# A change to a kernel

A Trainium2 kernel in Tile. Each change is traced through the code before it is run; then its result is given, and at the end why.

## The kernel

This version passes the check below. Parts that the changes do not touch are left out, as marked.

~~~python
from contextlib import ExitStack, nullcontext
import concourse.bass as bass
import concourse.tile as tile
from concourse import mybir
from concourse._compat import with_exitstack
from concourse.masks import make_identity
F32 = mybir.dt.float32
F32R = mybir.dt.float32r
F16 = mybir.dt.float16
I32 = mybir.dt.int32
U32 = mybir.dt.uint32
AF = mybir.ActivationFunctionType
ALU = mybir.AluOpType
AX = mybir.AxisListType
PSUM = bass.MemoryType.PSUM
DRAM = bass.MemoryType.DRAM
P = 128
T = 2048
H = 512
NT = T // P
NG = T // 512
HC = H // P
NE = 32
NI = 256
TOPK = 4
NP_MAX = (T * TOPK - NE * (P + 1)) // (2 * P) + NE
NS_MAX = NE
NP_STATIC = 27
NS_STATIC = 27
NB = 2 * NP_MAX + NS_MAX
N_NEAR = 2
EXP_ZERO = -110.0
def run(gen):
    for _ in gen:
# ... lines 35 to 41 stand in the diff
        while done < (k + 1) * n_side / n_main:
            if next(side, "end") == "end":
# ... lines 44 to 49 stand in the diff
    const = ctx.enter_context(tc.tile_pool(name="const", bufs=1))
    dram = ctx.enter_context(tc.tile_pool(name="dram", bufs=1, space=DRAM))
    ps = ctx.enter_context(tc.tile_pool(name="ps", bufs=4, space=PSUM))
    apool = ctx.enter_context(tc.tile_pool(name="apool", bufs=1))
    def wk(name):
        return ps.tile([P, 512], F32, tag="wk", name=name)
    def acc(name):
        return ps.tile([P, 512], F32, tag="acc", name=name)
    def mm3(o, lhs, rhs, start, stop):
        nc.tensor.matmul(o, lhs[0], rhs[0], start=start, stop=False)
        nc.tensor.matmul(o, lhs[0], rhs[1], start=False, stop=False)
        nc.tensor.matmul(o, lhs[1], rhs[0], start=False, stop=stop)
    def lo_of(o, x, hi):
        nc.vector.tensor_tensor(o, x, hi.bitcast(F32), ALU.subtract)
    ident = const.tile([P, P], F32, name="ident")
# ... lines 65 to 71 stand in the diff
    dist = const.tile([P, NT], F32, name="dist")
    nc.vector.tensor_copy(dist, dist_i)
    def column(name, src):
        t = const.tile([P, HC], F32, name=name)
        with nc.allow_non_contiguous_dma(reason="a vector by partition"):
            nc.scalar.dma_start(t, src.rearrange("(c p) -> p c", p=P))
        return t
    def row(pool, name, src, n=H):
# ... lines 80 to 82 left out
    h_d = dram.tile([T, H], F32, name="h_d")
    y_d = dram.tile([NB * P, H], F32, name="y_d")
    A = [apool.tile([P, H], F32, name=f"A{i}") for i in range(NT)]
    rs0 = const.tile([P, NT], F32, name="rs0")
    nb0 = const.tile([P, NT], F32, name="nb0")
    def rstd(pool, var, eps, name):
        n = var.shape[1]
        ve = pool.tile([P, n], F32, tag="ve", name=f"ve_{name}")
        nc.vector.tensor_scalar_add(ve, var, eps)
        r = pool.tile([P, n], F32, tag="rstd", name=f"rstd_{name}")
        nc.gpsimd.tensor_tensor(r, ve, mhalf[:, :n], ALU.pow)
        return r
    def neg_mul(o, m, r):
        nc.vector.scalar_tensor_tensor(o, m, -1.0, r, ALU.mult, ALU.mult)
    def stats(pool, mv, x):
        st = pool.tile([P, 6], F32, tag="st", name="st")
        nc.vector.bn_stats(st, x)
        nc.vector.bn_aggr(mv, st)
    rt = ctx.enter_context(tc.tile_pool(name="rt", bufs=1))
    oh = [rt.tile([P, 4, TOPK, NE], F16, name=f"oh{g}") for g in range(NG)]
    wj = [rt.tile([P, 4, TOPK], F32, name=f"wj{g}") for g in range(NG)]
    mask = rt.tile([P, NT, NE], F16, name="mask")
    slot_i = rt.tile([P, NT * TOPK], I32, name="slot_i")
# ... lines 106 to 141 stand in the diff
            n2s.append(x1)
            yield
        r2 = rstd(sm, mv2[:, :n, 1], 1e-12, f"c{key}")
        nb2 = sm.tile([P, n], F32, tag="nb2", name=f"nb2_{key}")
        neg_mul(nb2, mv2[:, :n, 0], r2)
        for t in range(n):
            nc.scalar.activation(
# ... lines 149 to 184 stand in the diff
        EB = row(w2, "EB", a["ffn_e_bias"], NE)
        cg = column("cg", a["attn_cm_g"])
# ... lines 187 to 236 stand in the diff
        def prep_a(g, xts):
            n2s = []
            yield from ln_steps(xts, n2s, g, slice(4 * g, 4 * g + 4))
            mix = []
            for c in range(HC):
                pt = wk(f"ptm{g}_{c}")
                for t in range(4):
                    nc.tensor.transpose(
                        pt[:, t * P : (t + 1) * P], n2s[t][:, c * P : (c + 1) * P], ident)
                cs = slice(c, c + 1)
                u = p2.tile([P, 513], F32, tag="tsc", name=f"u{g}_{c}", bufs=3)
                nc.scalar.activation(u[:, 1:512], pt[:, 0:511], AF.Identity, bias=b2[:, cs], scale=k1[:, cs])
                if g == 0:
                    nc.gpsimd.tensor_copy(u[:, 0:1], k0[:, cs])
                else:
                    nc.scalar.activation(u[:, 0:1], prevn[c], AF.Identity, bias=b2[:, cs], scale=k1[:, cs])
                last = const.tile([P, 1], F32, tag=f"lastn{c}", name=f"lastn{g}_{c}", bufs=2)
                nc.scalar.copy(last, pt[:, 511:512])
                prevn[c] = last
                nc.vector.scalar_tensor_tensor(u[:, 0:512], pt, k2[:, cs], u[:, 0:512], ALU.mult, ALU.add)
                mix.append(split(u[:, 0:512], f"m{g}_{c}"))
                yield
            for t in range(4):
                s = slice(t * P, (t + 1) * P)
                pr = wk(f"pr{g}_{t}")
                for c in range(HC):
                    mm3(pr, (mix[c][0][:, s], mix[c][1][:, s]), (wr[0][:, c, :], wr[1][:, c, :]),
                        c == 0, c == HC - 1)
# ... lines 265 to 271 stand in the diff
                xt = load_x(i)
                h0 = p2.tile([P, 513], F32, tag="tsc", name=f"h0_{i}", bufs=3)[:, :H]
                nc.scalar.activation(h0, xt, AF.Identity, bias=nb0[:, i : i + 1], scale=rs0[:, i : i + 1])
                nc.vector.tensor_tensor(A[i], A[i], W2, ALU.mult)
                x2 = p2.tile([P, H], F32, tag="nat", name=f"x2_{i}", bufs=8)
                nc.vector.tensor_tensor(x2, A[i], h0, ALU.add)
                stats(sm, mv[:, t, :], x2)
                nc.gpsimd.tensor_tensor(A[i], x2, xt, ALU.add)
# ... lines 280 to 286 stand in the diff
                nc.vector.scalar_tensor_tensor(x3, x3, r3[:, t : t + 1], B3, ALU.mult, ALU.add)
                stats(sm, mv4[:, t, :], x3)
                yield
            r4 = rstd(sm, mv4[:, :, 1], 1e-12, f"e{g}")
            nb4 = sm.tile([P, 4], F32, tag="nb4", name=f"nb4_{g}")
            neg_mul(nb4, mv4[:, :, 0], r4)
            for t in range(4):
                nc.scalar.activation(x3s[t], x3s[t], AF.Identity,
                                     bias=nb4[:, t : t + 1], scale=r4[:, t : t + 1])
            yield
            xc = []
            for c in range(HC):
                pt = wk(f"ptc{g}_{c}")
# ... lines 300 to 302 left out
                x = p2.tile([P, 513], F32, tag="tsc", name=f"xcf{g}_{c}", bufs=3)
# ... lines 304 to 308 left out
                    nc.gpsimd.memset(x[:, 0:1], 0.0)
                else:
                    nc.gpsimd.tensor_copy(x[:, 0:1], prevc[c])
                prevc[c] = last
# ... lines 313 to 363 stand in the diff
                    raw[:, 0, :].rearrange("p (c n) -> p c n", c=HC),
                    w_up[:, s].rearrange("(c p) n -> p c n", p=P))
            if ic >= 0:
                nc.sync.dma_start(raw[:, 1, :], w_down[ic * P : (ic + 1) * P, :])
            u = slice(0 if ic + 1 < n_ic else 1, 2 if ic >= 0 else 1)
            nc.scalar.copy(hi[:, u, :], raw[:, u, :])
            lo_of(lo[:, u, :], raw[:, u, :], hi[:, u, :])
            ws[ic] = hi, lo
        def up(ic):
            hi, lo = ws[ic - 1]
            pk = wk(f"{name}pk{ic}")
            for c in range(HC):
# ... lines 376 to 387 stand in the diff
            hi, lo = ws.pop(ic)
            kh, kl = ks.pop(ic)
            for t in range(4):
                q = slice(t * P, (t + 1) * P)
                mm3(accs[t], (kh[:, q], kl[:, q]), (hi[:, 1, :], lo[:, 1, :]), ic == 0, ic == n_ic - 1)
        load(-1)
        load(0)
        up(0)
        for ic in range(n_ic):
            if ic + 1 < n_ic:
                up(ic + 1)
# ... lines 399 to 405 stand in the diff
                            compare_op=ALU.is_gt, fill=0.0)
    iota_e = w2.tile([P, NE], F32, name="iota_e")
    ie_i = w2.tile([P, NE], I32, name="ie_i")
    nc.gpsimd.iota(ie_i, pattern=[[1, NE]], base=0, channel_multiplier=0)
    nc.vector.tensor_copy(iota_e, ie_i)
    def cmix(g):
        xc = xcs.pop(g)
        rcs = []
        for t in range(4):
            s = slice(1 + t * P, 1 + (t + 1) * P)
            pr = wk(f"prc{g}_{t}")
            for c in range(HC):
                mm3(pr, (xc[c][0][:, s], xc[c][1][:, s]), (wcr[0][:, c, :], wcr[1][:, c, :]),
                    c == 0, c == HC - 1)
            rc = p2.tile([P, H], F32, tag="rc", name=f"rc{g}_{t}", bufs=4)
            nc.scalar.activation(rc, pr, AF.Sigmoid)
            rcs.append(rc)
# ... lines 423 to 436 stand in the diff
        nb5 = sm.tile([P, 4], F32, tag="nb5", name=f"nb5_{g}")
        neg_mul(nb5, mv[:, :, 0], r5)
        yield
        hs = []
        for t in range(4):
            i = 4 * g + t
            h = p2.tile([P, H], F32, tag="nat", name=f"hn{i}", bufs=8)
# ... lines 444 to 448 left out
        for c in range(HC):
            pt = wk(f"ptg{g}_{c}")
            for t in range(4):
                nc.tensor.transpose(pt[:, t * P : (t + 1) * P], hs[t][:, c * P : (c + 1) * P], ident)
            hT = p2.tile([P, 513], F32, tag="tsc", name=f"hT{g}_{c}", bufs=3)
# ... lines 454 to 456 left out
        lg = p2.tile([P, 513], F32, tag="tsc", name=f"lg{g}", bufs=3)[:NE, :H]
# ... lines 458 to 510 left out
        pr = p2.tile([P, H], F32, tag="nat", name=f"rpr{g}", bufs=8).rearrange("p (t j e) -> p t j e", t=4, j=TOPK)
# ... lines 512 to 518 left out
        V.tensor_scalar(sw, sw, 2.5, None, ALU.mult)
        V.tensor_tensor(wj[g], wj[g], sw.unsqueeze(2).to_broadcast([P, 4, TOPK]), ALU.mult)
        with nc.allow_low_precision(reason="zeros and ones"):
            V.tensor_reduce(mask[:, 4 * g : 4 * g + 4, :], oht.rearrange("p t j e -> p t e j"), AX.X, ALU.add)
# ... lines 523 to 558 stand in the diff
    nc.gpsimd.affine_select(before, before, pattern=[[1, P]], base=0, channel_multiplier=-1,
                            compare_op=ALU.is_gt, fill=0.0)
    ones16 = rp.tile([P, P], F16, name="ones16")
    nc.gpsimd.memset(ones16, 1.0)
    tmp_i = rp.tile([P, P], I32, name="tmp_i")
    iota_q = rp.tile([P, P], F16, name="iota_q")
# ... lines 565 to 568 left out
    tokf = rp.tile([P, NT], F32, name="tokf")
    nc.vector.tensor_copy(tokf, tok_ii)
    k_i = rp.tile([P, NT], I32, name="k_i")
    nc.gpsimd.iota(k_i, pattern=[[P, NT]], base=0, channel_multiplier=0)
    kf = rp.tile([P, NT], F32, name="kf")
# ... lines 574 to 592 stand in the diff
        nps = rp.tile([P, 2, NE], F32, name="nps")
        V.tensor_reduce(nps[:, 1, :], ge, AX.X, ALU.add)
        V.tensor_reduce(nps[:, 0, :], ge.rearrange("p e (k o) -> p e k o", o=2)[:, :, :, 1], AX.X, ALU.add)
        V.scalar_tensor_tensor(nps[:, 1, :], nps[:, 0, :], -2.0, nps[:, 1, :], ALU.mult, ALU.add)
# ... lines 597 to 616 left out
        lim = rp.tile([P, NE], F32, name="lim")
        V.tensor_scalar(lim, nps[:, 0, :], 2.0 * P, None, ALU.mult)
        st = rp.tile([P, 2, NE], F32, name="start")
        V.tensor_tensor(st, ends, nps, ALU.subtract)
        V.tensor_scalar(st[:, 0, :], st[:, 0, :], 2.0 * P, None, ALU.mult)
        V.tensor_scalar(st[:, 1, :], st[:, 1, :], float(P), float(2 * NP_MAX * P), ALU.mult, ALU.add)
        V.tensor_tensor(st[:, 1, :], st[:, 1, :], st[:, 0, :], ALU.subtract)
        V.tensor_tensor(st[:, 1, :], st[:, 1, :], lim, ALU.subtract)
# ... lines 625 to 679 stand in the diff
    def gather_x(pool, b):
        xg = pool.tile([P, H], F32, tag="xg", name=f"xg{b}", bufs=4)
        nc.gpsimd.indirect_dma_start(
            out=xg, out_offset=None, in_=h_d[:, :],
            in_offset=bass.IndirectOffsetOnAxis(ap=tok_i[:, b : b + 1], axis=0))
# ... lines 685 to 692 left out
    def split_w(pool, w, perm, key):
        h = pool.tile([P, 2 * H], F32R, tag="ewh", name=f"ewh{key}", bufs=4)
        l = pool.tile([P, 2 * H], F32R, tag="ewl", name=f"ewl{key}", bufs=4)
        hv, lv = perm(h), perm(l)
        nc.scalar.copy(hv, w)
        lo_of(lv, w, hv)
        return h, l
    def relu2(pool, pu, n, key):
# ... lines 701 to 709 stand in the diff
        py = wk(f"py{b}")
        for s in range(2):
            qs = slice(q[s], q[s] + P)
            ws = slice(s * H, (s + 1) * H)
# ... lines 714 to 717 left out
    def pair(pool, p):
        key = f"p{p}"
        wu, wd = expert_weights(pool, p, key)
        xv = [gather_x(pool, 2 * p + u) for u in range(2)]
# ... lines 722 to 725 left out
        xh = pool.tile([P, 2 * H], F32R, tag="exh", name=f"exh{key}")
        xl = pool.tile([P, 2 * H], F32R, tag="exl", name=f"exl{key}")
# ... lines 728 to 749 left out
    def single(pool, n):
        key = f"s{n}"
        b = 2 * NP_MAX + n
        wu, wd = expert_weights(pool, P + n, key)
        xv = gather_x(pool, b)
        yield
        wds = split_w(pool, wd.rearrange("p s n -> p (s n)"), lambda w: w, f"d{key}")
# ... lines 757 to 763 stand in the diff
        uv = wu.rearrange("p c (i s) -> p c s i", s=2)
        for s in range(2):
            for c in range(4):
                nc.tensor.matmul(pu[:, s * P : (s + 1) * P], uv[:, c, s, :], xT[:, c * P : (c + 1) * P],
                                 start=c == 0, stop=c == 3)
        k = relu2(pool, pu, 2 * P, key)
# ... lines 770 to 785 stand in the diff
            if n < NP_STATIC:
# ... lines 787 to 807 stand in the diff
                nc.vector.scalar_tensor_tensor(
                    A[i], yg, wj[g][:, t, j : j + 1], A[i], ALU.mult, ALU.add)
# ... lines 810 to 820 stand in the diff
_NAMES = [
    "attn_x", "attn_ln1_g", "attn_ln1_b", "attn_ln2_g", "attn_ln2_b", "attn_tm_g", "attn_tm_b",
    "attn_time_decay", "attn_time_first", "attn_Wv", "attn_Wr", "attn_Wo", "attn_bo", "attn_cm_g",
    "attn_cm_b", "attn_Wck", "attn_Wcv", "attn_Wcr", "ffn_gate_w", "ffn_e_bias", "ffn_Wu", "ffn_Wd",
# ... lines 825 to 841 left out
~~~

## The check

Each version is built for the chip and then run in the instruction-level simulator with its race detector on. The run must end, and the outputs must be finite and agree with the reference within bounds. A version can fail by a data race, a semaphore race, a deadlock, NaN or inf, wrong values, a read of memory that it has not written, or a refusal by the build. The simulator fills memory that was never written with NaN and refuses most reads of bytes that still belong to an earlier tile. Tile gives a tile its slot at its first write; tiles of one tag take their slots in the order in which the code first writes them, while other ready work may be reordered; a deadlock over slots is found when the kernel is built.

## Change 1, to the kernel above

~~~diff
--- before.py
+++ after.py
@@ -35,7 +35,8 @@
         pass
 def chain(*gens):
     for gen in gens:
-        yield from gen
+        for _ in gen:
+            yield
 def weave(main, n_main, side, n_side):
     done = 0
     for k, _ in enumerate(main):
@@ -44,6 +45,13 @@
                 break
             done += 1
     run(side)
+def place(main, side, plan):
+    for n in plan:
+        for _ in range(n):
+            next(side, None)
+        next(main, None)
+    run(side)
+PLAN = (2, 0, 1, 5, 0, 3, 4, 4, 1, 1, 1)
 @with_exitstack
 def fused_kernel(ctx, tc, a, out):
     nc = tc.nc
@@ -65,7 +73,7 @@
     make_identity(nc, ident)
     ones = const.tile([P, P], F32, name="ones")
     nc.gpsimd.memset(ones, 1.0)
-    mhalf = const.tile([P, 4], F32, name="mhalf")
+    mhalf = const.tile([P, 8], F32, name="mhalf")
     nc.gpsimd.memset(mhalf, -0.5)
     dist_i = const.tile([P, NT], I32, name="dist_i")
     nc.gpsimd.iota(dist_i, pattern=[[-P, NT]], base=T - 1, channel_multiplier=-1)
@@ -106,36 +114,38 @@
     tok_i = rt.tile([P, NB], I32, name="tok_i")
     eb_i = rt.tile([1, 2 * P], I32, name="eb_i")
     over_i = rt.tile([1, 1], I32, name="over_i")
+    ff = ctx.enter_context(tc.tile_pool(name="ff", bufs=2))
     p2ctx = ctx.enter_context(ExitStack())
     w2 = p2ctx.enter_context(tc.tile_pool(name="w2", bufs=1))
     p2 = p2ctx.enter_context(tc.tile_pool(name="p2", bufs=2))
-    sm = p2ctx.enter_context(tc.tile_pool(name="sm", bufs=2))
+    sm = sm_ = p2ctx.enter_context(tc.tile_pool(name="sm", bufs=2))
     def load_x(i, tag="xt", bufs=5):
         xt = p2.tile([P, H], F32, tag=tag, name=f"{tag}{i}", bufs=bufs)
         nc.sync.dma_start(xt, a["attn_x"][0, i * P : (i + 1) * P, :])
         return xt
-    def ln_steps(xts, n2s, key, save=None):
+    def ln_steps(xts, n2s, key, save=None, sm=None, nat=("nat", 8)):
         n = len(xts)
-        mv = sm.tile([P, 4, 2], F32, tag="mv", name=f"mv0_{key}")
+        sm = sm or sm_
+        mv = sm.tile([P, 4, 2], F32, tag="mv", name=f"mv0_{key}", bufs=4)
         for t in range(n):
             stats(sm, mv[:, t, :], xts[t])
             if t % 2:
                 yield
         mean, var = mv[:, :n, 0], mv[:, :n, 1]
-        r = rstd(sm, var, 1e-5, f"a{key}")
+        ve = sm.tile([P, 2, n], F32, tag="ve2", name=f"ve2_{key}")
+        nc.vector.tensor_scalar_add(ve[:, 0, :], var, 1e-5)
+        nc.vector.scalar_tensor_tensor(ve[:, 1, :], ve[:, 0, :], 1e-12, var, ALU.mult, ALU.add)
+        rs = sm.tile([P, 2, n], F32, tag="rs2", name=f"rs2_{key}")
+        nc.gpsimd.tensor_tensor(rs.rearrange("p u n -> p (u n)"), ve.rearrange("p u n -> p (u n)"),
+                                mhalf[:, : 2 * n], ALU.pow)
+        s1 = rs[:, 1, :]
         if save is not None:
-            nc.vector.tensor_copy(rs0[:, save], r)
-            neg_mul(nb0[:, save], mean, r)
-        v1 = sm.tile([P, n], F32, tag="v1", name=f"v1_{key}")
-        nc.vector.tensor_tensor(v1, var, r, ALU.mult)
-        nc.vector.tensor_tensor(v1, v1, r, ALU.mult)
-        r1 = rstd(sm, v1, 1e-12, f"b{key}")
-        s1 = sm.tile([P, n], F32, tag="s1", name=f"s1_{key}")
-        nc.vector.tensor_tensor(s1, r, r1, ALU.mult)
-        yield
-        mv2 = sm.tile([P, 4, 2], F32, tag="mv", name=f"mv1_{key}")
+            nc.vector.tensor_copy(rs0[:, save], rs[:, 0, :])
+            neg_mul(nb0[:, save], mean, rs[:, 0, :])
+        yield
+        mv2 = sm.tile([P, 4, 2], F32, tag="mv", name=f"mv1_{key}", bufs=4)
         for t in range(n):
-            x1 = p2.tile([P, H], F32, tag="nat", name=f"x1_{key}_{t}", bufs=8)
+            x1 = p2.tile([P, H], F32, tag=nat[0], name=f"x1_{key}_{t}", bufs=nat[1])
             nc.vector.scalar_tensor_tensor(x1, xts[t], mv[:, t, 0:1], G1, ALU.subtract, ALU.mult)
             nc.vector.scalar_tensor_tensor(x1, x1, s1[:, t : t + 1], B1, ALU.mult, ALU.add)
             stats(sm, mv2[:, t, :], x1)
@@ -149,36 +159,102 @@
                 n2s[t], n2s[t], AF.Identity, bias=nb2[:, t : t + 1], scale=r2[:, t : t + 1])
         yield
     def split(src, key):
-        h = p2.tile([P, 513], F32R, tag="xh", name=f"xh{key}", bufs=8)
-        nc.scalar.copy(h[:, : src.shape[1]], src)
-        l = p2.tile([P, 513], F32R, tag="xl", name=f"xl{key}", bufs=8)
-        lo_of(l[:, : src.shape[1]], src, h[:, : src.shape[1]])
+        n = src.shape[1]
+        h = ff.tile([P, 513], F32R, tag="xh", name=f"xh{key}", bufs=8)
+        nc.scalar.copy(h[:, :n], src)
+        l = ff.tile([P, 513], F32R, tag="xl", name=f"xl{key}", bufs=8)
+        lo_of(l[:, :n], src, h[:, :n])
         return h, l
     with ExitStack() as w1ctx:
         w1 = w1ctx.enter_context(tc.tile_pool(name="w1", bufs=1))
+        smf = w1ctx.enter_context(tc.tile_pool(name="smf", bufs=2))
         td1 = w1.tile([1, H], F32, name="td1")
         nc.sync.dma_start(td1, a["attn_time_decay"].rearrange("(o h) -> o h", o=1))
-        xnear = []
-        for i in range(NT - N_NEAR, NT):
-            xnear.append(w1.tile([P, H], F32, name=f"xnear{i}"))
-            nc.sync.dma_start(xnear[-1], a["attn_x"][0, i * P : (i + 1) * P, :])
-        x0s = [load_x(i) for i in range(4)]
+        xnear = [load_x(i) for i in range(NT - 2, NT)]
         G1 = row(w2, "G1", a["attn_ln1_g"])
         B1 = row(w2, "B1", a["attn_ln1_b"])
+        wv_raw = []
+        for u in range(2):
+            wv_raw.append(ff.tile([P, 2, H], F32, tag="fraw", name=f"wv_raw{u}"))
+            nc.sync.dma_start(
+                wv_raw[u], a["attn_Wv"][2 * u * P : 2 * (u + 1) * P, :].rearrange("(c p) n -> p c n", p=P))
         TD = row(w1, "TD", a["attn_time_decay"])
         g2 = column("g2", a["attn_tm_g"])
         b2 = column("b2", a["attn_tm_b"])
         tf = column("tf", a["attn_time_first"])
-        wg = w1.tile([P, HC, H], F32, name="wg")
-        nc.sync.dma_start(wg, a["attn_Wv"].rearrange("(c p) n -> p c n", p=P))
-        def split_w(name, src):
+        x0s = [load_x(i) for i in range(3)]
+        def split_w(name, src, eng):
             hi, lo = [w2.tile([P, HC, H], F32R, name=f"{name}_{x}") for x in ("hi", "lo")]
             for c in range(HC):
                 raw = p2.tile([P, H], F32, tag="nat", name=f"{name}raw{c}", bufs=8)
                 nc.sync.dma_start(raw, src[c * P : (c + 1) * P, :])
                 nc.scalar.copy(hi[:, c, :], raw)
-                lo_of(lo[:, c, :], raw, hi[:, c, :])
+                eng.tensor_tensor(lo[:, c, :], raw, hi[:, c, :].bitcast(F32), ALU.subtract)
             return hi, lo
+        k0 = const.tile([P, HC], F32, name="k0")
+        k1 = const.tile([P, HC], F32, name="k1")
+        k2 = const.tile([P, HC], F32, name="k2")
+        nc.vector.tensor_tensor(k0, tf, b2, ALU.mult)
+        nc.vector.tensor_scalar(k1, tf, -1.0, 1.0, ALU.mult, ALU.add)
+        nc.vector.tensor_tensor(k1, k1, g2, ALU.mult)
+        nc.vector.tensor_tensor(k2, tf, g2, ALU.mult)
+        tdmax = w1.tile([1, 1], F32, name="tdmax")
+        nc.vector.reduce_max(tdmax, td1, axis=AX.X)
+        far = w1.tile([1, 1], I32, name="far")
+        nc.vector.tensor_scalar(far, tdmax, EXP_ZERO / (N_NEAR * P), None, ALU.is_ge)
+        vm = const.tile([P, HC], F32, name="vm")
+        nc.gpsimd.memset(vm, 0.0)
+        wv = []
+        for u in range(2):
+            hi = ff.tile([P, 2, H], F32R, tag="fhi", name=f"wv_hi{u}")
+            nc.scalar.copy(hi, wv_raw[u])
+            lo = ff.tile([P, 2, H], F32R, tag="flo", name=f"wv_lo{u}")
+            lo_of(lo, wv_raw[u], hi)
+            wv.append((hi, lo))
+        def decayed(n2s, i0, decs):
+            for u in range(2):
+                nc.scalar.activation(decs[u], TD, AF.Exp, scale=dist[:, i0 + u : i0 + u + 1])
+            xs = []
+            for b in range(2):
+                pt = wk(f"ptv{i0}_{b}")
+                x = p2.tile([P, 513], F32, tag="tsc", name=f"xv{i0}_{b}", bufs=3)
+                for c in range(2):
+                    for u in range(2):
+                        o = c * 2 * P + u * P
+                        nc.tensor.transpose(pt[:, o : o + P], n2s[u][:, (2 * b + c) * P : (2 * b + c + 1) * P], ident)
+                    k = 2 * b + c
+                    o = slice(c * 2 * P, (c + 1) * 2 * P)
+                    nc.scalar.activation(x[:, o], pt[:, o], AF.Identity, bias=b2[:, k : k + 1], scale=g2[:, k : k + 1])
+                xs.append(split(x[:, 0:512], f"v{i0}_{b}"))
+            for u in range(2):
+                pv = acc(f"v{i0 + u}")
+                for c in range(HC):
+                    o = slice(c % 2 * 2 * P + u * P, c % 2 * 2 * P + (u + 1) * P)
+                    mm3(pv, [x[:, o] for x in xs[c // 2]], [w[:, c % 2, :] for w in wv[c // 2]], c == 0, c == HC - 1)
+                nc.vector.tensor_tensor(decs[u], pv, decs[u], ALU.mult)
+            ps_ = wk(f"vsum{i0}")
+            for hc in range(HC):
+                for u in range(2):
+                    nc.tensor.matmul(ps_[:, hc : hc + 1], decs[u][:, hc * P : (hc + 1) * P], ones[:, 0:1],
+                                     start=u == 0, stop=u == 1)
+            nc.vector.tensor_tensor(vm, vm, ps_[:, :HC], ALU.add)
+        n2s = []
+        near_ln = ln_steps(xnear, n2s, "near")
+        next(near_ln)
+        far_v = nc.values_load(far, min_val=0, max_val=1)
+        with tc.If(far_v > 0):
+            for i in range(0, NT - N_NEAR, 2):
+                n2f, xf, decs = [], [], []
+                for u in range(2):
+                    xf.append(ff.tile([P, H], F32, tag="fkh", name=f"xf{i + u}"))
+                    nc.sync.dma_start(xf[u], a["attn_x"][0, (i + u) * P : (i + u + 1) * P, :])
+                    decs.append(ff.tile([P, H], F32, tag="fkl", name=f"decf{i + u}"))
+                run(ln_steps(xf, n2f, f"f{i}", sm=smf, nat=("rc", 4)))
+                decayed(n2f, i, decs)
+        run(near_ln)
+        wr = split_w("wr", a["attn_Wr"], nc.vector)
+        x0s.append(load_x(3))
+        warm = const.tile([P, 1], F32, name="warm")
         BO = row(w1, "BO", a["attn_bo"])
         G3 = row(w2, "G3", a["attn_ln2_g"])
         B3 = row(w2, "B3", a["attn_ln2_b"])
@@ -187,50 +263,6 @@
         cb = column("cb", a["attn_cm_b"])
         gw = w2.tile([P, HC, NE], F32, name="gw")
         nc.scalar.dma_start(gw, a["ffn_gate_w"].rearrange("(c p) e -> p c e", p=P))
-        Dacc = w1.tile([P, H], F32, name="Dacc")
-        nc.gpsimd.memset(Dacc, 0.0)
-        Ms = w1.tile([P, HC, H], F32, name="Ms")
-        nc.gpsimd.memset(Ms, 0.0)
-        k0 = const.tile([P, HC], F32, name="k0")
-        k1 = const.tile([P, HC], F32, name="k1")
-        k2 = const.tile([P, HC], F32, name="k2")
-        nc.vector.tensor_tensor(k0, tf, b2, ALU.mult)
-        nc.vector.tensor_scalar(k1, tf, -1.0, 1.0, ALU.mult, ALU.add)
-        nc.vector.tensor_tensor(k1, k1, g2, ALU.mult)
-        nc.vector.tensor_tensor(k2, tf, g2, ALU.mult)
-        def decayed(M, n2, i, start, stop):
-            d = p2.tile([P, H], F32, tag="nat", name=f"dec{i}", bufs=8)
-            nc.scalar.activation(d, TD, AF.Exp, scale=dist[:, i : i + 1])
-            nc.vector.tensor_tensor(Dacc, Dacc, d, ALU.add)
-            dh, dl = split(d, f"d{i}")
-            nh, nl = split(n2, f"n{i}")
-            for c in range(HC):
-                s = slice(c * P, (c + 1) * P)
-                mm3(M[c], (nh[:, s], nl[:, s]), (dh[:, :H], dl[:, :H]), start, stop)
-        tdmax = w1.tile([1, 1], F32, name="tdmax")
-        nc.vector.reduce_max(tdmax, td1, axis=AX.X)
-        far = w1.tile([1, 1], I32, name="far")
-        nc.vector.tensor_scalar(far, tdmax, EXP_ZERO / (N_NEAR * P), None, ALU.is_ge)
-        far_v = nc.values_load(far, min_val=0, max_val=1)
-        with tc.If(far_v > 0):
-            M2 = [acc(f"M2_{c}") for c in range(HC)]
-            n_far = NT - N_NEAR
-            for i in range(0, n_far, 2):
-                xf = []
-                for k in (i, i + 1):
-                    xf.append(load_x(k, "nat", 8))
-                n2s = []
-                run(ln_steps(xf, n2s, f"f{i}"))
-                for k in (0, 1):
-                    decayed(M2, n2s[k], i + k, i + k == 0, i + k == n_far - 1)
-            for c in range(HC):
-                nc.vector.tensor_tensor(Ms[:, c, :], Ms[:, c, :], M2[c], ALU.add)
-        n2s = []
-        run(ln_steps(xnear, n2s, "near"))
-        M = [acc(f"M{c}") for c in range(HC)]
-        for k in range(N_NEAR):
-            decayed(M, n2s[k], NT - N_NEAR + k, k == 0, k == N_NEAR - 1)
-        wr = split_w("wr", a["attn_Wr"])
         prevn = [None] * HC
         prevc = [None] * HC
         xcs = {}
@@ -265,7 +297,7 @@
                 nc.scalar.activation(A[4 * g + t], pr, AF.Sigmoid)
                 yield
         def prep_b(g):
-            mv = sm.tile([P, 4, 2], F32, tag="mv", name=f"mv3_{g}")
+            mv = sm.tile([P, 4, 2], F32, tag="mv", name=f"mv3_{g}", bufs=4)
             x3s = []
             for t in range(4):
                 i = 4 * g + t
@@ -280,7 +312,7 @@
                 x3s.append(x2)
                 yield
             r3 = rstd(sm, mv[:, :, 1], 1e-12, f"d{g}")
-            mv4 = sm.tile([P, 4, 2], F32, tag="mv", name=f"mv4_{g}")
+            mv4 = sm.tile([P, 4, 2], F32, tag="mv", name=f"mv4_{g}", bufs=4)
             for t in range(4):
                 x3 = x3s[t]
                 nc.vector.scalar_tensor_tensor(x3, x3, mv[:, t, 0:1], G3, ALU.subtract, ALU.mult)
@@ -313,51 +345,30 @@
                 xc.append(split(x, f"c{g}_{c}"))
                 yield
             xcs[g] = xc
-        run(prep_a(0, x0s))
-        for c in range(HC):
-            nc.vector.tensor_tensor(Ms[:, c, :], Ms[:, c, :], M[c], ALU.add)
-        bwp = wk("bwp")
-        for hc in range(HC):
-            for c in range(HC):
-                nc.tensor.matmul(
-                    bwp[:, hc : hc + 1], wg[:, c, hc * P : (hc + 1) * P], b2[:, c : c + 1],
-                    start=c == 0, stop=c == HC - 1,
-                )
-        bw = const.tile([P, HC], F32, name="bw")
-        nc.vector.tensor_copy(bw, bwp[:, :HC])
-        pd = wk("pd")
-        for hc in range(HC):
-            nc.tensor.matmul(pd[:, hc : hc + 1], Dacc[:, hc * P : (hc + 1) * P], ones[:, 0:1],
-                             start=True, stop=True)
-        for c in range(HC):
-            nc.vector.scalar_tensor_tensor(
-                Ms[:, c, :], Ms[:, c, :], g2[:, c : c + 1], wg[:, c, :], ALU.mult, ALU.mult)
-        pv = wk("pv")
-        for hc in range(HC):
-            for c in range(HC):
-                nc.tensor.matmul(
-                    pv[:, hc : hc + 1], Ms[:, c, hc * P : (hc + 1) * P], ones[:, 0:1],
-                    start=c == 0, stop=c == HC - 1)
-        vm = w1.tile([P, HC], F32, name="vm")
-        nc.vector.tensor_tensor(vm, bw, pd[:, :HC], ALU.mult)
-        nc.vector.tensor_tensor(vm, vm, pv[:, :HC], ALU.add)
+        decayed(n2s, NT - N_NEAR,
+                [p2.tile([P, H], F32, tag="nat", name=f"decn{u}", bufs=8) for u in range(2)])
+        nc.scalar.activation(warm, mhalf[:, 0:1], AF.Sigmoid)
+        first = prep_a(0, x0s)
+        for _ in range(12):
+            next(first)
         pw = wk("pw")
         for c in range(HC):
             wo = p2.tile([P, H], F32, tag="nat", name=f"wo{c}", bufs=8)
             nc.sync.dma_start(wo, a["attn_Wo"][c * P : (c + 1) * P, :])
             vb = w1.tile([P, P], F32, tag="vb", name=f"vb{c}", bufs=2)
-            nc.vector.tensor_scalar(vb, ones, vm[:, c : c + 1], None, ALU.mult)
+            nc.scalar.mul(vb, ones, vm[:, c : c + 1])
             nc.tensor.matmul(pw, vb, wo, start=c == 0, stop=c == HC - 1)
         W2 = const.tile([P, H], F32, name="W2")
         nc.vector.tensor_tensor(W2, pw, BO, ALU.add)
-        wcr = split_w("wcr", a["attn_Wcr"])
+        run(first)
+        wcr = split_w("wcr", a["attn_Wcr"], nc.gpsimd)
         run(prep_b(0))
-    def ffn(pool, name, n_ic, w_up, w_down, rhs, accs):
+    def ffn(name, n_ic, w_up, w_down, rhs, accs):
         ws, ks = {}, {}
         def load(ic):
-            raw = pool.tile([P, 2, H], F32, tag="fraw", name=f"{name}raw{ic}")
-            hi = pool.tile([P, 2, H], F32R, tag="fhi", name=f"{name}hi{ic}")
-            lo = pool.tile([P, 2, H], F32R, tag="flo", name=f"{name}lo{ic}")
+            raw = ff.tile([P, 2, H], F32, tag="fraw", name=f"{name}raw{ic}")
+            hi = ff.tile([P, 2, H], F32R, tag="fhi", name=f"{name}hi{ic}")
+            lo = ff.tile([P, 2, H], F32R, tag="flo", name=f"{name}lo{ic}")
             if ic + 1 < n_ic:
                 s = slice((ic + 1) * P, (ic + 2) * P)
                 nc.sync.dma_start(
@@ -376,12 +387,12 @@
                 q = slice(c * P, (c + 1) * P)
                 mm3(pk, (hi[:, 0, q], lo[:, 0, q]), (rhs[c][0][:, 0:512], rhs[c][1][:, 0:512]),
                     c == 0, c == HC - 1)
-            r = pool.tile([P, H], F32, tag="fr", name=f"{name}r{ic}")
+            r = ff.tile([P, H], F32, tag="fr", name=f"{name}r{ic}")
             nc.scalar.activation(r, pk, AF.Relu)
             nc.scalar.activation(r, r, AF.Square)
-            kh = pool.tile([P, H], F32R, tag="fkh", name=f"{name}kh{ic}")
+            kh = ff.tile([P, H], F32R, tag="fkh", name=f"{name}kh{ic}")
             nc.vector.tensor_copy(kh, r)
-            kl = pool.tile([P, H], F32R, tag="fkl", name=f"{name}kl{ic}")
+            kl = ff.tile([P, H], F32R, tag="fkl", name=f"{name}kl{ic}")
             lo_of(kl, r, kh)
             ks[ic] = kh, kl
         def down(ic):
@@ -399,7 +410,6 @@
                 load(ic + 1)
             down(ic)
             yield
-    p3 = p2ctx.enter_context(tc.tile_pool(name="p3", bufs=2))
     lt = w2.tile([P, 4, 4], F32, name="lt")
     nc.gpsimd.memset(lt, 1.0)
     nc.gpsimd.affine_select(lt, lt, pattern=[[1, 4], [-1, 4]], base=0, channel_multiplier=0,
@@ -423,14 +433,14 @@
             if t % 2:
                 yield
         vc = [acc(f"vc{g}_{t}") for t in range(4)]
-        yield from ffn(p3, f"c{g}_", 16, a["attn_Wck"], a["attn_Wcv"], xc, vc)
+        yield from ffn(f"c{g}_", 16, a["attn_Wck"], a["attn_Wcv"], xc, vc)
         for t in range(4):
             i = 4 * g + t
             nc.vector.tensor_tensor(rcs[t], rcs[t], vc[t], ALU.mult)
             nc.vector.tensor_tensor(A[i], A[i], rcs[t], ALU.add)
     def route(g):
         V = nc.vector
-        mv = sm.tile([P, 4, 2], F32, tag="mv", name=f"mv5_{g}")
+        mv = sm.tile([P, 4, 2], F32, tag="mv", name=f"mv5_{g}", bufs=4)
         for t in range(4):
             stats(sm, mv[:, t, :], A[4 * g + t])
         r5 = rstd(sm, mv[:, :, 1], 1e-5, f"f{g}")
@@ -523,36 +533,7 @@
         for i in range(4 * g, 4 * g + 4):
             V.tensor_tensor(cum[:, i + 1, :], cum[:, i, :], mask[:, i, :], ALU.add)
         yield
-    def load_h(pool, g, out_):
-        hs = []
-        for t in range(4):
-            i = 4 * g + t
-            h = pool.tile([P, H], F32, tag="nat", name=f"hl{i}", bufs=8 if pool is p2 else 4)
-            nc.sync.dma_start(h, h_d[i * P : (i + 1) * P, :])
-            hs.append(h)
-        for c in range(HC):
-            pt = wk(f"pth{g}_{c}")
-            for t in range(4):
-                nc.tensor.transpose(pt[:, t * P : (t + 1) * P], hs[t][:, c * P : (c + 1) * P], ident)
-            h = pool.tile([P, 513], F32R, tag="xh", name=f"hh{g}_{c}", bufs=8 if pool is p2 else 6)
-            nc.scalar.copy(h[:, 0:512], pt)
-            l = pool.tile([P, 513], F32R, tag="xl", name=f"hlo{g}_{c}", bufs=8 if pool is p2 else 6)
-            lo_of(l[:, 0:512], pt, h[:, 0:512])
-            out_.append((h, l))
-            yield
-    def shared(pool, g, hT):
-        ac = [acc(f"so{g}_{t}") for t in range(4)]
-        yield from ffn(pool, f"s{g}_", 8, a["ffn_Wsu"], a["ffn_Wsd"], hT, ac)
-        for t in range(4):
-            i = 4 * g + t
-            nc.vector.tensor_tensor(A[i], A[i], ac[t], ALU.add)
-    def fill_y():
-        zero = p2.tile([P, H], F32, tag="nat", name="zero", bufs=8)
-        nc.gpsimd.memset(zero, 0.0)
-        for b in list(range(2 * NP_STATIC, 2 * NP_MAX)) + list(range(2 * NP_MAX + NS_STATIC, NB)):
-            nc.scalar.dma_start(y_d[b * P : (b + 1) * P, :], zero)
-            if b % 4 == 3:
-                yield
+        yield from rank_group(g)
     rp = p2ctx.enter_context(tc.tile_pool(name="rp", bufs=1))
     before = rp.tile([P, P], F16, name="before")
     nc.gpsimd.memset(before, 1.0)
@@ -574,19 +555,75 @@
     nc.vector.tensor_copy(kf, k_i)
     cum = rp.tile([P, NT + 1, NE], F16, name="cum")
     nc.gpsimd.memset(cum[:, 0, :], 0.0)
+    rank = rp.tile([P, NT, NE], F32, name="rank")
+    qs = [rp.tile([P, 4 * TOPK], F32, name=f"qs{g}") for g in range(NG)]
+    def rank_group(g):
+        V = nc.vector
+        ts = slice(4 * g, 4 * g + 4)
+        pk = wk(f"prank{g}")
+        nc.tensor.matmul(pk[:, : 4 * NE], before, mask[:, ts, :].rearrange("p t e -> p (t e)"), start=True, stop=False)
+        nc.tensor.matmul(pk[:, : 4 * NE], ones16, cum[:, ts, :].rearrange("p t e -> p (t e)"), start=False, stop=True)
+        nc.scalar.copy(rank[:, ts, :].rearrange("p t e -> p (t e)"), pk[:, : 4 * NE])
+        yield
+        rj = pick(rank, g, f"rank{g}")
+        q_i = rp.tile([P, 4 * TOPK], I32, tag="q_i", name=f"q_i{g}")
+        V.tensor_copy(q_i, rj)
+        V.tensor_scalar(q_i, q_i, P - 1, None, ALU.bitwise_and)
+        V.tensor_copy(qs[g], q_i)
+        yield
+    def pick(x, g, key):
+        pr = p2.tile([P, H], F32, tag="nat", name=f"pick{key}", bufs=8)
+        pr = pr.rearrange("p (t j e) -> p t j e", t=4, j=TOPK)
+        nc.vector.tensor_tensor(
+            pr, oh[g], x[:, 4 * g : 4 * g + 4, :].unsqueeze(2).to_broadcast([P, 4, TOPK, NE]), ALU.mult)
+        r = rp.tile([P, 4 * TOPK], F32, tag="picked", name=f"picked{key}", bufs=4)
+        nc.vector.tensor_reduce(r.rearrange("p (t j) -> p t j", t=4), pr, AX.X, ALU.add)
+        return r
+    qh_space = [p2.tile([P, H], F32, tag="xt", name=f"qh{k}", bufs=5) for k in range(5)]
+    qh_space = [x.bitcast(F16) for x in qh_space + [G1, B1, W2]]
+    def qh_of(k):
+        return qh_space[k // 8][:, k % 8 * P : (k % 8 + 1) * P]
+    def spread_q(g):
+        for k in range(4 * TOPK * g, 4 * TOPK * (g + 1)):
+            c = k % (4 * TOPK)
+            nc.vector.tensor_scalar(qh_of(k), iota_q, qs[g][:, c : c + 1], tokf[:, k // TOPK : k // TOPK + 1],
+                                    ALU.is_equal, ALU.mult)
+            if k % 4 == 3:
+                yield
+    def load_h(pool, tag, bufs, g, out_):
+        hs = []
+        for t in range(4):
+            i = 4 * g + t
+            h = pool.tile([P, H], F32, tag=tag, name=f"hl{i}", bufs=bufs)
+            nc.sync.dma_start(h, h_d[i * P : (i + 1) * P, :])
+            hs.append(h)
+        for c in range(HC):
+            pt = wk(f"pth{g}_{c}")
+            for t in range(4):
+                nc.tensor.transpose(pt[:, t * P : (t + 1) * P], hs[t][:, c * P : (c + 1) * P], ident)
+            out_.append(split(pt, f"h{g}_{c}"))
+            yield
+    def shared(g, hT):
+        ac = [acc(f"so{g}_{t}") for t in range(4)]
+        yield from ffn(f"s{g}_", 8, a["ffn_Wsu"], a["ffn_Wsd"], hT, ac)
+        for t in range(4):
+            i = 4 * g + t
+            nc.vector.tensor_tensor(A[i], A[i], ac[t], ALU.add)
+    def fill_y():
+        zero = p2.tile([P, H], F32, tag="nat", name="zero", bufs=8)
+        nc.gpsimd.memset(zero, 0.0)
+        for b in list(range(2 * NP_STATIC, 2 * NP_MAX)) + list(range(2 * NP_MAX + NS_STATIC, NB)):
+            nc.scalar.dma_start(y_d[b * P : (b + 1) * P, :], zero)
+            if b % 4 == 3:
+                yield
     def slots():
         V = nc.vector
         def wide(name):
             return p2.tile([P, H], F32, tag="nat", name=name, bufs=8)
-        pk = wk("prank")
-        nc.tensor.matmul(pk, before, mask.rearrange("p t e -> p (t e)"), start=True, stop=False)
-        nc.tensor.matmul(pk, ones16, cum[:, :NT, :].rearrange("p t e -> p (t e)"), start=False, stop=True)
         pc = wk("pcnt")
         nc.tensor.matmul(pc[:, :NE], ones16, cum[:, NT, :], start=True, stop=True)
         cnt = rp.tile([P, NE], F32, name="cnt")
         V.tensor_copy(cnt, pc[:, :NE])
-        rank = wide("rank")
-        nc.scalar.copy(rank, pk)
         ge = wide("ge").rearrange("p (e k) -> p e k", e=NE)
         V.tensor_tensor(ge, cnt.unsqueeze(2).to_broadcast([P, NE, NT]),
                         kf.unsqueeze(1).to_broadcast([P, NE, NT]), ALU.is_gt)
@@ -625,55 +662,49 @@
         def by_e(x):
             return x.unsqueeze(1).to_broadcast([P, NT, NE])
         slot = wide("slot").rearrange("p (t e) -> p t e", e=NE)
-        rv = rank.rearrange("p (t e) -> p t e", e=NE)
-        V.tensor_tensor(slot, rv, by_e(lim), ALU.is_ge)
+        V.tensor_tensor(slot, rank, by_e(lim), ALU.is_ge)
         V.tensor_tensor(slot, slot, by_e(st[:, 1, :]), ALU.mult)
-        V.tensor_tensor(rv, rv, by_e(st[:, 0, :]), ALU.add)
-        V.tensor_tensor(slot, slot, rv, ALU.add)
-        yield
-        sj = rp.tile([P, NT, TOPK], F32, name="sj")
+        V.tensor_tensor(rank, rank, by_e(st[:, 0, :]), ALU.add)
+        V.tensor_tensor(slot, slot, rank, ALU.add)
+        yield
+        n = NT * TOPK
+        sj = rp.tile([P, n], F32, name="sj")
         for g in range(NG):
-            pr = wide(f"spr{g}").rearrange("p (t j e) -> p t j e", t=4, j=TOPK)
-            for t in range(4):
-                V.tensor_tensor(pr[:, t], oh[g][:, t],
-                                slot[:, 4 * g + t].unsqueeze(1).to_broadcast([P, TOPK, NE]), ALU.mult)
-            V.tensor_reduce(sj[:, 4 * g : 4 * g + 4, :], pr, AX.X, ALU.add)
-            yield
-        n = NT * TOPK
-        sjf = sj.rearrange("p t j -> p (t j)")
-        V.tensor_copy(slot_i, sjf)
+            gs = slice(4 * TOPK * g, 4 * TOPK * (g + 1))
+            V.tensor_copy(sj[:, gs], pick(slot, g, f"slot{g}"))
+        V.tensor_copy(slot_i, sj)
         b_i = rp.tile([P, n], I32, name="b_i")
         V.tensor_scalar(b_i, slot_i, 7, None, ALU.logical_shift_right)
         bf = rp.tile([P, n], F32, name="bf")
         V.tensor_copy(bf, b_i)
-        qf = rp.tile([P, n], F32, name="qf")
-        V.scalar_tensor_tensor(qf, bf, -float(P), sjf, ALU.mult, ALU.add)
-        yield
+        yield
+        yield from spread_q(3)
         ptok = wk("ptok")
         for k in range(n):
-            i = k // TOPK
-            qh = rp.tile([P, P], F16, tag="qh", name=f"qh{k}", bufs=4)
-            V.tensor_scalar(qh, iota_q, qf[:, k : k + 1], None, ALU.is_equal)
             bh = rp.tile([P, NB], F16, tag="bh", name=f"bh{k}", bufs=4)
-            V.tensor_scalar(bh, iota_q[:, :NB], bf[:, k : k + 1], tokf[:, i : i + 1],
-                            ALU.is_equal, ALU.mult)
-            nc.tensor.matmul(ptok[:, :NB], qh, bh, start=k == 0, stop=k == n - 1)
-            if k % 4 == 3:
+            V.tensor_scalar(bh, iota_q[:, :NB], bf[:, k : k + 1], None, ALU.is_equal)
+            nc.tensor.matmul(ptok[:, :NB], qh_of(k), bh, start=k == 0, stop=k == n - 1)
+            if k % 16 == 15:
                 yield
         V.tensor_copy(tok_i, ptok[:, :NB])
         yield
     def prep(g):
         yield from prep_a(g, [load_x(4 * g + t) for t in range(4)])
         yield from prep_b(g)
-    N_PREP, N_ROUTE, N_CMIX, N_SLOTS = 31, 8, 18, 25
-    hT0 = []
+    N_PREP, N_ROUTE, N_CMIX = 29, 11, 18
+    hT = [[] for _ in range(NG)]
     weave(cmix(0), N_CMIX, prep(1), N_PREP)
     weave(cmix(1), N_CMIX, chain(prep(2), route(0)), N_PREP + N_ROUTE)
     weave(cmix(2), N_CMIX, chain(prep(3), route(1)), N_PREP + N_ROUTE)
-    weave(cmix(3), N_CMIX, chain(route(2), load_h(p2, 0, hT0), fill_y()), N_ROUTE + 4 + 12)
-    weave(shared(p3, 0, hT0), 8, chain(route(3), slots()), N_ROUTE + N_SLOTS)
+    weave(cmix(3), N_CMIX,
+          chain(route(2), spread_q(0), spread_q(1), spread_q(2), load_h(p2, "nat", 8, 0, hT[0]), fill_y()),
+          N_ROUTE + 3 * 4 + 4 + 6)
+    s1 = shared(1, hT[1])
+    place(chain(shared(0, hT[0]), s1), chain(route(3), load_h(p2, "nat", 8, 1, hT[1]), slots()), PLAN)
+    run(load_h(p2, "nat", 8, 2, hT[2]))
     p2ctx.close()
     wloads = []
+    KB = 2
     def expert_of(col):
         with tc.issue_after(wloads[-2].ins) if len(wloads) > 1 else nullcontext():
             return nc.sync.value_load(eb_i[0:1, col : col + 1], min_val=0, max_val=NE - 1)
@@ -701,9 +732,9 @@
         r = pool.tile([P, H], F32, tag="er", name=f"er{key}")
         nc.scalar.activation(r[:, :n], pu[:, :n], AF.Relu)
         nc.scalar.activation(r[:, :n], r[:, :n], AF.Square)
-        kh = pool.tile([P, H], F32R, tag="ekh", name=f"ekh{key}")
+        kh = pool.tile([P, H], F32R, tag="ekh", name=f"ekh{key}", bufs=KB)
         nc.vector.tensor_copy(kh[:, :n], r[:, :n])
-        kl = pool.tile([P, H], F32R, tag="ekl", name=f"ekl{key}")
+        kl = pool.tile([P, H], F32R, tag="ekl", name=f"ekl{key}", bufs=KB)
         lo_of(kl[:, :n], r[:, :n], kh[:, :n])
         return kh, kl
     def down_y(pool, k, q, wd, b):
@@ -757,7 +788,7 @@
         px = wk(f"px{key}")
         for c in range(4):
             nc.tensor.transpose(px[:, c * P : (c + 1) * P], xv[:, c, :], ident)
-        xT = pool.tile([P, 2 * H], F32, tag="exT", name=f"exT{key}")[:, :H]
+        xT = pool.tile([P, H], F32, tag="exT", name=f"exT{key}")
         nc.scalar.copy(xT, px)
         yield
         pu = wk(f"pu{key}")
@@ -770,16 +801,15 @@
         yield
         down_y(pool, k, (0, P), wds, b)
         yield
+    DEEP = (0, 1, 2, 3)
+    ORDER = (1, 2, 3, 0)
     def pipelined(blocks):
-        live, depth = [], 4
-        blocks = list(blocks)
-        for k in range(len(blocks) + depth - 1):
-            for d in reversed(range(depth)):
-                if 0 <= k - d < len(blocks):
-                    next(blocks[k - d])
+        for k in range(len(blocks) + DEEP[3]):
+            for d in ORDER:
+                if 0 <= k - DEEP[d] < len(blocks):
+                    next(blocks[k - DEEP[d]])
             yield
     with ExitStack() as p4ctx:
-        pf = p4ctx.enter_context(tc.tile_pool(name="pf", bufs=2))
         pe = p4ctx.enter_context(tc.tile_pool(name="pe", bufs=2))
         blocks = []
         for n in range(max(NP_STATIC, NS_STATIC)):
@@ -787,21 +817,19 @@
                 blocks.append(pair(pe, n))
             if n < NS_STATIC:
                 blocks.append(single(pe, n))
-        hT1 = []
-        weave(pipelined(blocks), len(blocks) + 3, chain(load_h(pf, 1, hT1), shared(pf, 1, hT1)), 13)
+        weave(pipelined(blocks), len(blocks) + DEEP[3], s1, 6)
         over_v = nc.values_load(over_i, min_val=0, max_val=1)
         wloads.clear()
         with tc.If(over_v > 0):
             run(pipelined([pair(pe, n) for n in range(NP_STATIC, NP_MAX)]
                           + [single(pe, n) for n in range(NS_STATIC, NS_MAX)]))
     with ExitStack() as p5ctx:
-        pf = p5ctx.enter_context(tc.tile_pool(name="pf2", bufs=2))
         pc = p5ctx.enter_context(tc.tile_pool(name="pc", bufs=2))
         def combine(i, store):
             g, t = i // 4, i % 4
             for j in range(TOPK):
                 k = i * TOPK + j
-                yg = pc.tile([P, H], F32, tag="yg", name=f"yg{k}", bufs=12)
+                yg = pc.tile([P, H], F32, tag="yg", name=f"yg{k}", bufs=16)
                 nc.gpsimd.indirect_dma_start(
                     out=yg, out_offset=None, in_=y_d[:, :],
                     in_offset=bass.IndirectOffsetOnAxis(ap=slot_i[:, k : k + 1], axis=0))
@@ -810,11 +838,9 @@
             if store:
                 nc.scalar.dma_start(out[0, i * P : (i + 1) * P, :], A[i])
             yield
-        hT2, hT3 = [], []
-        run(load_h(pf, 2, hT2))
-        weave(shared(pf, 2, hT2), 8, chain(*[combine(i, True) for i in range(8)]), 8)
-        run(load_h(pf, 3, hT3))
-        weave(shared(pf, 3, hT3), 8,
+        weave(shared(2, hT[2]), 8,
+              chain(load_h(pc, "hn", 4, 3, hT[3]), *[combine(i, True) for i in range(8)]), 12)
+        weave(shared(3, hT[3]), 8,
               chain(*[combine(i, True) for i in range(8, 12)], *[combine(i, False) for i in range(12, NT)]), 8)
         for i in range(12, NT):
             nc.scalar.dma_start(out[0, i * P : (i + 1) * P, :], A[i])
~~~

### Trace

1. Inventory, in diff order.
   - `chain` iterates instead of delegating. `place` and `PLAN` are new.
   - `mhalf` widens to 8 columns.
   - Pool `ff` opens before `p2ctx`. It takes tags `xh`, `xl` (8 each), `fraw`, `fhi`, `flo`, `fr`, `fkh`, `fkl` (2 each).
   - `ln_steps` fuses two powers, gains pool and tag arguments, and `mv` gets 4 buffers.
   - The `w1` block computes v directly: `wv` in `ff` tags, `xnear` in `xt`, `decayed` rewritten, `vm` in const.
   - `prep_a(0)` is cut at 12 steps around `pw`. `wcr` is split on gpsimd.
   - `p3`, `pf` and `pf2` go. `route` ends in `rank_group`.
   - `pick`, `qh_space` and `spread_q` are new. `slots` shrinks.
   - The final weaves change. `exT` halves, `ORDER` changes, `yg` goes to 16, and `hn` is new.

2. Fused powers. `ve[:,1]` is (var+1e-5)·1e-12 + var. The old product r·r1 is 1/sqrt((var+eps)(var/(var+eps)+1e-12)), which is the same expression. With n=4, `mhalf[:, : 2 * n]` is 8 columns, all set by the memset. With n=2 it is 4. Values hold.

3. `xt` slots (5). First writes are xnear0, xnear1, x0, x1, x2, which fill all five. `x0s.append(load_x(3))` stands after `run(near_ln)`, whose `scalar_tensor_tensor(x1, xts[t], ...)` is the last reader of `xnear`. A slot therefore frees without needing x3.

4. `decayed`, values. For b=0, c=0,1 the four transposes fill columns 0–511 of `pt`, and `x[:, o]` covers 0–255 then 256–511. `split(x[:, 0:512])` thus reads only written bytes. For c=3, u=1 the slice is 384–511 of `xs[1]`, paired with `wv[1][:, 1]`, rows 384–511 of Wv. This is channel chunk 3 on both sides. In `ps_`, each column's group (u=0 start, u=1 stop) ends before the next column starts. The Trainium skill's PSUM page says `first_mm` clears bits, not data, so finished columns survive. `vm` is memset before the adds.

5. Does the `If` collide with the suspended `near_ln`? The near part holds `mv0_near` in `sm` and `xnear` in `xt`. The `If` uses `smf`, `rc`, `fkh`, `fkl`, `tsc`, `xh` and `xl`. `wv_hi`/`wv_lo` sit in `fhi`/`flo`, which the `If` does not allocate. First trip: xf0, xf1 take both `fkh` slots; the second trip's need only the first trip's `x1` reads. No cycle appears.

6. `nat` (8): two near `x1`, four `wrraw`, two `decn`, then `x1_0_*`. The raws free after `split_w`, before group 0 needs four. `prep_a(0)` yields 2+1+4+1 in `ln_steps`, then 4 mixes, so 12 steps end after the last transpose of `n2s`. The `wo` tiles then have room. `W2` is written before `prep_b(0)` reads it.

7. Rank and slot. `qs` is rank AND 127. Both start rows are multiples of 128 (`2.0 * P`, `float(P)`, `2 * NP_MAX * P`, and `lim` in units of 256), so slot mod 128 equals rank mod 128. `pick(rank, ...)` for group 3 runs in `route(3)`, before `slots` adds the starts into `rank`. The token factor moves from `bh` to `qh`; 2047 is exact in F16, and the product is unchanged.

8. `qh_space` lifetime. Tiles are made before `prep(1)` loads `xt`, but a slot comes at first write, in `spread_q(0)`, inside the `cmix(3)` weave. `prep(3)` ended one weave earlier. 64 pieces of 128 F16 need 8 tiles of 1024: five `xt`, then G1 (k 40–47), B1 (48–55), W2 (56–63). The first G1 write is in `spread_q(2)`, after the last `ln_steps`. W2's last reader is `prep_b(3)`. `spread_q(2)` follows `route(2)`, which wrote `qs[2]`; `spread_q(3)` is in `slots`, after `route(3)`. The bitcast to a narrower type relies on the tile call scaling the last dimension, which is not shown.

9. `place`. Side steps before each main step accumulate to 2, 2, 3, 8, 8, 11, 15, 19, 20, 21, 22. `route(3)` has 10 and `load_h` 4, so `hT[1]` is full after 14. Main step 9 ends `shared(0)` and begins `s1`, at 20. `hT[1]` is ready. When `place` returns, the chain object may be closed. Does that close `s1`? `for _ in gen: yield` does not forward the close, and the name `s1` keeps it alive. Later it has 5 yields plus its end, which matches 6.

10. `xh`/`xl` (8). hT0 and hT1 fill eight. `load_h` 2 follows the end of `shared(0)`, freeing four. hT3 is loaded in the weave after `s1` has run out, freeing hT1. `ff` outlives `p2ctx`, so hT2 stays valid.

11. Space. In the expert phase, `pf` held 12 split tiles of 2052 bytes plus 8192 of `nat`; `ff` holds 16, near equal, and `exT` saves 4 KiB. The late p2 phase gains about 1.4 KiB (`rank` 2048, `qs`, `picked`, less `qh`, `qf`). No total can be formed with lines left out.

12. `ORDER = (1, 2, 3, 0)`. Block k-2 now writes `ekh` before block k-3 reads its own: two live, `KB = 2`. For `ewh` (4), assuming a pair splits both weights at step 1 (those lines are left out), alternating blocks give 1+1+2 or 1+2+1, exactly 4.

13. The overflow branch has consecutive pairs (27 to 46). On that assumption the count is 1+2+2 = 5. Is that a deadlock? The fifth split waits until k-2's up weights or k-3's down weights are released. `down_y` of k-3 needs its ready `kh` and a `wk` bank, preceded in tag order by k-1's transposes and k-2's `pu`; neither depends on the fifth split. Other ready work may move ahead, so the slot frees. It costs time only.

14. Operand legality. gpsimd's subtract for `wcr` touches SBUF only. `pick` reads SBUF. `rank_group` evacuates PSUM by ScalarE. The two pointer scalars of `spread_q` are both F32, so they have the same dtype, as the Trainium skill's VectorE page requires. `nc.scalar.mul` with a `[P,1]` operand suits an ACTIVATE scale, which may be a per-partition pointer.

15. Weighing. No fault was followed to a failure. The riskiest new access is the overwriting of G1, B1 and W2 by `spread_q`; it is closed by the `cmix(2)` weave, which exhausts `prep(3)` first. Residual risk lies in the unseen pair body under the new `ORDER`, and in space. The forecast is a pass.

Verdict before the run: it passes the check (chance of passing: 75 in 100).

### Result

The version passed the check.

## Why change 1 passed

A near version deadlocked:

~~~text
DeadlockException: Deadlock detected!
Tile xt3_1032 (needed by I-1033, InstDMACopy from kernel.py::123) is waiting for a slot of tag 'xt' of pool 'p2' (bufs=5); all of that tag's slots are held by xt0_152, xt14_132, xt15_134, xt1_154, xt2_156.
Tile mv0_f0_207 (needed by I-202, BassTileConditionalBlock from kernel.py::246) is waiting for a slot of tag 'mv' of pool 'sm' (bufs=2); only 1 of that tag's slots is held (by mv0_near_181), but this control-flow block can't start until as many are free as its body uses.
[cut]
~~~

From that version to this one (the hunks that bear on the fault; 10 others are left out):

~~~diff
--- before.py
+++ after.py
@@ -118,12 +119,13 @@
     w2 = p2ctx.enter_context(tc.tile_pool(name="w2", bufs=1))
     p2 = p2ctx.enter_context(tc.tile_pool(name="p2", bufs=2))
-    sm = p2ctx.enter_context(tc.tile_pool(name="sm", bufs=2))
+    sm = sm_ = p2ctx.enter_context(tc.tile_pool(name="sm", bufs=2))
     def load_x(i, tag="xt", bufs=5):
         xt = p2.tile([P, H], F32, tag=tag, name=f"{tag}{i}", bufs=bufs)
         nc.sync.dma_start(xt, a["attn_x"][0, i * P : (i + 1) * P, :])
         return xt
-    def ln_steps(xts, n2s, key, save=None):
+    def ln_steps(xts, n2s, key, save=None, sm=None, nat=("nat", 8)):
         n = len(xts)
-        mv = sm.tile([P, 4, 2], F32, tag="mv", name=f"mv0_{key}")
+        sm = sm or sm_
+        mv = sm.tile([P, 4, 2], F32, tag="mv", name=f"mv0_{key}", bufs=4)
         for t in range(n):
             stats(sm, mv[:, t, :], xts[t])
@@ -131,18 +133,18 @@
                 yield
         mean, var = mv[:, :n, 0], mv[:, :n, 1]
-        r = rstd(sm, var, 1e-5, f"a{key}")
+        ve = sm.tile([P, 2, n], F32, tag="ve2", name=f"ve2_{key}")
+        nc.vector.tensor_scalar_add(ve[:, 0, :], var, 1e-5)
+        nc.vector.scalar_tensor_tensor(ve[:, 1, :], ve[:, 0, :], 1e-12, var, ALU.mult, ALU.add)
+        rs = sm.tile([P, 2, n], F32, tag="rs2", name=f"rs2_{key}")
+        nc.gpsimd.tensor_tensor(rs.rearrange("p u n -> p (u n)"), ve.rearrange("p u n -> p (u n)"),
+                                mhalf[:, : 2 * n], ALU.pow)
+        s1 = rs[:, 1, :]
         if save is not None:
-            nc.vector.tensor_copy(rs0[:, save], r)
-            neg_mul(nb0[:, save], mean, r)
-        v1 = sm.tile([P, n], F32, tag="v1", name=f"v1_{key}")
-        nc.vector.tensor_tensor(v1, var, r, ALU.mult)
-        nc.vector.tensor_tensor(v1, v1, r, ALU.mult)
-        r1 = rstd(sm, v1, 1e-12, f"b{key}")
-        s1 = sm.tile([P, n], F32, tag="s1", name=f"s1_{key}")
-        nc.vector.tensor_tensor(s1, r, r1, ALU.mult)
-        yield
-        mv2 = sm.tile([P, 4, 2], F32, tag="mv", name=f"mv1_{key}")
+            nc.vector.tensor_copy(rs0[:, save], rs[:, 0, :])
+            neg_mul(nb0[:, save], mean, rs[:, 0, :])
+        yield
+        mv2 = sm.tile([P, 4, 2], F32, tag="mv", name=f"mv1_{key}", bufs=4)
         for t in range(n):
-            x1 = p2.tile([P, H], F32, tag="nat", name=f"x1_{key}_{t}", bufs=8)
+            x1 = p2.tile([P, H], F32, tag=nat[0], name=f"x1_{key}_{t}", bufs=nat[1])
             nc.vector.scalar_tensor_tensor(x1, xts[t], mv[:, t, 0:1], G1, ALU.subtract, ALU.mult)
             nc.vector.scalar_tensor_tensor(x1, x1, s1[:, t : t + 1], B1, ALU.mult, ALU.add)
@@ -166,4 +168,5 @@
     with ExitStack() as w1ctx:
         w1 = w1ctx.enter_context(tc.tile_pool(name="w1", bufs=1))
+        smf = w1ctx.enter_context(tc.tile_pool(name="smf", bufs=2))
         td1 = w1.tile([1, H], F32, name="td1")
         nc.sync.dma_start(td1, a["attn_time_decay"].rearrange("(o h) -> o h", o=1))
@@ -207,13 +210,9 @@
             nc.scalar.copy(hi, wv_raw[u])
             lo = ff.tile([P, 2, H], F32R, tag="flo", name=f"wv_lo{u}")
-            for c in range(2):
-                nc.gpsimd.tensor_tensor(lo[:, c, :], wv_raw[u][:, c, :], hi[:, c, :].bitcast(F32), ALU.subtract)
+            lo_of(lo, wv_raw[u], hi)
             wv.append((hi, lo))
-        def decayed(n2s, i0):
-            decs = []
+        def decayed(n2s, i0, decs):
             for u in range(2):
-                d = p2.tile([P, H], F32, tag="nat", name=f"dec{i0 + u}", bufs=8)
-                nc.scalar.activation(d, TD, AF.Exp, scale=dist[:, i0 + u : i0 + u + 1])
-                decs.append(d)
+                nc.scalar.activation(decs[u], TD, AF.Exp, scale=dist[:, i0 + u : i0 + u + 1])
             xs = []
             for b in range(2):
@@ -246,11 +245,15 @@
         with tc.If(far_v > 0):
             for i in range(0, NT - N_NEAR, 2):
-                n2f = []
-                run(ln_steps([load_x(i + u, "nat", 8) for u in range(2)], n2f, f"f{i}"))
-                decayed(n2f, i)
+                n2f, xf, decs = [], [], []
+                for u in range(2):
+                    xf.append(ff.tile([P, H], F32, tag="fkh", name=f"xf{i + u}"))
+                    nc.sync.dma_start(xf[u], a["attn_x"][0, (i + u) * P : (i + u + 1) * P, :])
+                    decs.append(ff.tile([P, H], F32, tag="fkl", name=f"decf{i + u}"))
+                run(ln_steps(xf, n2f, f"f{i}", sm=smf, nat=("rc", 4)))
+                decayed(n2f, i, decs)
         run(near_ln)
-        wr = split_w("wr", a["attn_Wr"])
+        wr = split_w("wr", a["attn_Wr"], nc.vector)
         x0s.append(load_x(3))
-        decayed(n2s, NT - N_NEAR)
+        warm = const.tile([P, 1], F32, name="warm")
         BO = row(w1, "BO", a["attn_bo"])
         G3 = row(w2, "G3", a["attn_ln2_g"])
~~~

The easiest break was the suspended near layer norm. `next(near_ln)` stops after both `stats` calls. `mv0_near` and the `xt` slots of both near tiles then stay held until `run(near_ln)`, which stands after `tc.If`.

The near version's far body took its `mv` tiles from the same pool `sm`, with two buffers. The message states the rule: the block "can't start until as many are free as its body uses", and one of the two slots was held by `mv0_near`. The tile could not be freed before the block, nor the block start before the tile was freed. `xt3` queued behind this, since xt14 and xt15 were among the five holders.

Here `run(ln_steps(xf, n2f, f"f{i}", sm=smf, nat=("rc", 4)))` gives the body its own statistics pool, so it takes nothing from `sm`. Its inputs and decay tiles use `fkh` and `fkl`, its `x1` uses `rc`. After the block, `run(near_ln)` frees both `xt` slots before `load_x(3)`. The added `bufs=4` on `mv` is extra room; whether it would have sufficed alone was not run.

The kernel before the change was protected otherwise: its near layer norm ran wholly after the `If`, and `xnear` had its own tiles in `w1`.

On a chip. No chip run of this version is shown, and a pass in the simulator leaves that open.

The trace in hindsight. The deciding step is 5: it asks about the suspended `near_ln` and closes on `smf`. It does not state the message's rule that the block needs all its slots free at its start, and its list leaves out the PSUM tags `wk` and `acc`. Step 3 depends on step 5, because the `If` stands before `run(near_ln)`, and a tag that both first write would put `run(near_ln)` behind the block. The last step ranked `spread_q` over G1, B1 and W2 as riskiest; the near run points to step 5 instead.



Step 8 assumed the scaling of the bitcast; steps 12 and 13 guessed the pair body; step 11 formed no total. The pass settles space and the absence of a build deadlock, the overflow branch included.

To carry over. When a generator is suspended across a `tc.If`, list the tiles it still holds and check, tag by tag, that the block's whole need is free without them. Then check that later loads of those tags wait only on work the block lets through.
